# A change to a kernel

A Trainium2 kernel in raw Bass. Each change is traced through the code before it is run; then its result is given, and at the end why.

## The inputs

From the reference program:

~~~python
kernel_name = 'mk_early_fusion_d1_tok_img1024_r4_daef81'
~~~

The reference program's inputs, by name, type and shape:

~~~text
x: float32 [8, 1, 256, 256]
txt: float32 [8, 77, 256]
L0_attn_log_neg_real: float32 [64]
L0_attn_imag: float32 [64]
L0_attn_B_mat: float32 [64, 256]
L0_attn_C_mat: float32 [256, 64]
L0_attn_D: float32 [256]
L0_attn_gamma: float32 [256]
L0_attn_beta: float32 [256]
L0_ffn_gate_w: float32 [8, 256]
L0_ffn_gate_b: float32 [8]
L0_ffn_w1: float32 [8, 256, 1024]
L0_ffn_b1: float32 [8, 1024]
L0_ffn_w2: float32 [8, 1024, 256]
L0_ffn_b2: float32 [8, 256]
~~~

## The kernel

This version passes the check below. Parts that the changes do not touch are left out, as marked.

~~~python
from contextlib import ExitStack
import concourse.bass as bass
from concourse import mybir
F32, F16, BF16 = mybir.dt.float32, mybir.dt.float16, mybir.dt.bfloat16
I32, U32 = mybir.dt.int32, mybir.dt.uint32
ALU, ACT, AX = mybir.AluOpType, mybir.ActivationFunctionType, mybir.AxisListType
P = 128
BATCH, IMG, TXT, D = 8, 256, 77, 256
L = IMG + TXT
NTOK = BATCH * L
NTXT = BATCH * TXT
IMG_TILES = BATCH * IMG // P
TXT_TILES = -(-NTXT // P)
TXT_LAST = NTXT - (TXT_TILES - 1) * P
NT = IMG_TILES + TXT_TILES
STATE = 64
E, HID, TOPK = 8, 1024, 2
KD, KH = D // P, HID // P
SLOT_TILES = (TOPK * NTOK + E * (P - 1)) // P
ROWS = NTOK + P
MID = NTOK // 2
XW = D + E
# ... lines 23 to 36 left out
def build(nc, t, out):
    with ExitStack() as ctx:
        def sb(name, shape, dt=F32):
            return ctx.enter_context(nc.sbuf_tensor(name, shape, dt))
        def sem(name):
            return ctx.enter_context(nc.semaphore(name))
        w1_parts = sb("w1_parts", [P, E, 2, KD, HID], F16)
        w2_parts = sb("w2_parts", [P, E, KH, 2, D], F16)
        b1_cols = sb("b1_cols", [P, E, KH])
        b1_scaled = sb("b1_scaled", [P, E, KH])
        ident = sb("ident", [P, P])
# ... lines 48 to 55 left out
        def take(*shape, dt=F32, bytes_each=4):
            n = 1
            for k in shape:
                n *= k
            words = -(-n * bytes_each // 4)
            a = arena[:, cursor[0]:cursor[0] + words]
            cursor[0] += words
            assert cursor[0] <= ARENA, cursor[0]
            if dt != F32:
                a = a.bitcast(dt)
            if len(shape) == 1:
                return a
            names = "abcd"[:len(shape)]
            return a.rearrange(f"p ({' '.join(names)}) -> p {' '.join(names)}", **dict(zip(names, shape)))
        w1_buf = [take(KD, HID), w1_parts[:, E - 1].rearrange("p a k h -> p (a k h)").bitcast(F32)
                  .rearrange("p (k h) -> p k h", k=KD)]
        w2_buf = [take(KH, D), w2_parts[:, E - 1].rearrange("p k a o -> p (k a o)").bitcast(F32)
# ... lines 73 to 81 left out
        x_top = take(2, D + 1)
        x_below = take(2, D + 1)
        corner = take(2, 2, D)
        h = [take(2, D) for _ in range(3)]
        u = [take(2, D) for _ in range(3)]
        u_t = take(KD, 2, P)
        xn_t = take(KD, 2, P)
        h_txt = take(TXT_TILES, D)
        u_txt = take(TXT_TILES, D)
        u_t_txt = take(KD, TXT_TILES, P)
# ... lines 92 to 94 left out
        decay = take(L)
        drive = take(L)
        state = take(L)
        tables_end = cursor[0]
        turned = take(IMG)
        turned_txt = take(TXT_TILES * P)
# ... lines 101 to 107 stand in the diff
        zeros = take(XW)
        cursor[0] = tables_at
        cmp8 = take(SLOT_TILES, E)
        r_a, r_b, r_c = (take(NT, E) for _ in range(3))
        pick = [take(NT, E) for _ in range(2)]
        assert cursor[0] <= tables_end
# ... lines 114 to 117 left out
        h_act = [take(HID) for _ in range(2)]
        h_hi = [take(KH, P, dt=F16, bytes_each=2) for _ in range(2)]
        h_lo = [take(KH, P, dt=F16, bytes_each=2) for _ in range(2)]
        cursor[0] = max(cursor[0], 2 * NT * (P + SLOT_TILES) // 2)
        x_slot = [take(XW) for _ in range(X_RING)]
        x_hi = [take(KD, P, dt=F16, bytes_each=2) for _ in range(2)]
        x_lo = [take(KD, P, dt=F16, bytes_each=2) for _ in range(2)]
        y_slot = [take(D) for _ in range(2)]
        y_gated = [take(D) for _ in range(2)]
        b2_rows = take(E, D)
        iota_slot = sb("iota_slot", [P, P], F16)
        iota_tile = sb("iota_tile", [P, SLOT_TILES])
        token_val = sb("token_val", [P, NT])
        valid = sb("valid", [P, NT])
        prefix_w = sb("prefix_w", [P, P], BF16)
        ones_w = sb("ones_w", [P, P], BF16)
        picked = sb("picked", [P, E, NT], BF16)
        ones_f = sb("ones_f", [P, NT * E])
        desc = sb("desc", [P, E])
        pad_row = sb("pad_row", [P, 1])
        mv = sb("mv", [P, 3, NT, 2])
        rstd = sb("rstd", [P, 3, NT])
# ... lines 140 to 155 left out
        sin_t = state
        bank = [ctx.enter_context(nc.psum_tensor(f"bank{i}", [P, 512], F32)) for i in range(8)]
        ps_ut, ps_v, ps_xnt, ps_logit, ps_rank, ps_slot = (bank[i] for i in (0, 1, 3, 4, 5, 6))
        ps_y = [bank[2], bank[7]]
        ps_h = [[bank[0], bank[1]], [bank[2], bank[3]]]
# ... lines 161 to 167 stand in the diff
        v_step = sem("v_step")
        p_step = sem("p_step")
        a_step = sem("a_step")
        zeroed = sem("zeroed")
        txt_zeroed = sem("txt_zeroed")
        trig_in = sem("trig_in")
        trig_done = sem("trig_done")
        tables_done = sem("tables_done")
        diff_v, diff_p, abs_done, sum_done = sem("diff_v"), sem("diff_p"), sem("abs_done"), sem("sum_done")
        h_done = sem("h_done")
        stats_done = [sem(f"stats_done{i}") for i in range(3)]
        rstd_done = [sem(f"rstd_done{i}") for i in range(3)]
# ... lines 180 to 191 stand in the diff
        xnt_psum, xnt_done = sem("xnt_psum"), sem("xnt_done")
        logits_done = sem("logits_done")
        squares_done, max_all = sem("squares_done"), sem("max_all")
        b1_max = sem("b1_max")
        scale_done = sem("scale_done")
# ... lines 197 to 206 left out
        tile_onehot = sem("tile_onehot")
        x_here = [sem(f"x_here{i}") for i in range(X_RING)]
        x_turned = sem("x_turned")
        xhi_done, xlo_done = sem("xhi_done"), sem("xlo_done")
        mm1_done, relu_done, split_done = sem("mm1_done"), sem("relu_done"), sem("split_done")
# ... lines 212 to 218 stand in the diff
        for part, (k0, k1) in PARTS.items():
            BACKS[-(-min(k1 * P, NTXT) // TXT)].append(part)
        BACK = [g for step in sorted(BACKS) for g in BACKS[step]]
        FRONT = [TXTG] + list(range(BATCH))
        def group(g):
            if g == TXTG:
                return TXT_TILES, IMG_TILES, h_txt, u_txt
            if g in PARTS:
                k0, k1 = PARTS[g]
                return k1 - k0, IMG_TILES + k0, h_txt[:, k0:k1, :], u_txt[:, k0:k1, :]
            return 2, 2 * g, h[g % 3], u[g % 3]
        def f_no(g):
            return 1 if g in PARTS else FRONT.index(g) + 1
        def b_no(g):
            return BACK.index(g) + 1
        def segments(g):
            k0, k1 = PARTS[g]
            for k in range(k0, k1):
                for b in range(BATCH):
# ... lines 238 to 241 left out
        def wait_rows_out(eng):
            for i in range(3):
                eng.wait_ge(h1_out[i], 16 * len(range(i, BATCH, 3)))
                eng.wait_ge(xn_out[i], 16 * len(range(i, BATCH, 3)))
            eng.wait_ge(rest_out, 16 * (2 + 2 * N_SEG))
        def over_slots(x):
            return x.rearrange("p (a j) -> p a j", a=1).broadcast_to([P, NT, SLOT_TILES])
        def per_token(x):
            return x.rearrange("p (t a) -> p t a", a=1).broadcast_to([P, NT, SLOT_TILES])
        block = ctx.enter_context(nc.Block())
        @block.sync
        def _(sp):
            sp.dma_start(small[:, 0:16], t["cols"]).then_inc(cols_in, 16)
            def load_x(b):
                if b >= 1:
                    sp.wait_ge(diff_v, b)
                    sp.wait_ge(diff_p, b)
                sp.dma_start(x_top, t["x"][b, 0:IMG, :].rearrange("(k p) w -> p k w", p=P)).then_inc(x_in, 16)
                sp.dma_start(x_below, t["x"][b, 1:IMG + 1, :].rearrange("(k p) w -> p k w", p=P)).then_inc(x_in, 16)
# ... lines 261 to 267 left out
                if e >= 2:
                    sp.wait_ge(lo2_done, frees(e))
                sp.dma_start(w2_stage(e), t["w2"][e].rearrange("(k p) o -> p k o", p=P)).then_inc(w2_in[w_buf(e)], 16)
            load_x(0)
            sp.wait_ge(txt_zeroed, 1)
# ... lines 273 to 281 stand in the diff
            sp.dma_start(out[NTOK:ROWS, :], zeros[:, 0:D]).then_inc(rest_out, 16)
            sp.dma_start(xn_dram[NTOK:ROWS, :], zeros).then_inc(rest_out, 16)
            def store(g, dst, src, txt_src, ready, signal):
                sp.wait_ge(ready, b_no(g))
                if g in PARTS:
                    for k, p0, p1, row in segments(g):
                        sp.dma_start(dst[row:row + p1 - p0, 0:D], txt_src[p0:p1, k, :]).then_inc(rest_out, 16)
                else:
                    sp.dma_start(dst[L * g:L * g + IMG, 0:D].rearrange("(k p) d -> p k d", p=P),
                                 src(g)).then_inc(signal[g % len(signal)], 16)
            for step in range(BATCH + 2):
                if step + 2 < BATCH:
                    load_x(step + 2)
                for g in BACKS.get(step - 1, []):
# ... lines 296 to 300 left out
                for g in BACKS.get(step, []):
                    store(g, out, lambda b: h[b % 3], h_txt, h1_done, h1_out)
            sp.wait_ge(gates_done, 1)
            gates_at = xn_dram[0:NTOK, D:XW].rearrange("(b l) e -> b l e", b=BATCH)
            for b in range(BATCH):
# ... lines 306 to 310 left out
        def _(pool):
            G = nc.gpsimd
            n = [0]
            def link(ins):
                n[0] += 1
                ins.then_inc(p_step, 1)
                pool.wait_ge(p_step, n[0])
            def per_column(x, k):
                return x.rearrange("p (a d) -> p a d", a=1).broadcast_to([P, k, D])
            G.memset(h_txt[96:P, TXT_TILES - 1, :], 0.0).then_inc(txt_zeroed, 1)
            pool.wait_ge(txt_zeroed, 1)
            G.memset(zeros, 0.0).then_inc(zeroed, 1)
            pool.wait_ge(zeroed, 1)
            link(G.memset(turned_txt[:, NTXT:], 0.0))
            link(G.memset(mhalf[:, :], -0.5))
            def rstd_of(g, which, no):
                k, t0, _, _ = group(g)
                pool.wait_ge(stats_done[which], no)
                link(G.tensor_scalar(vpe[:, which, t0:t0 + k], mv[:, which, t0:t0 + k, 1], EPS, None, ALU.add))
                ins = G.tensor_tensor(rstd[:, which, t0:t0 + k], vpe[:, which, t0:t0 + k], mhalf[:, 0:k], ALU.pow)
                if which < 2:
                    ins.then_inc(rstd_done[which], 1)
                    return
                link(ins)
                link(G.tensor_scalar(vpe[:, which, t0:t0 + k], mv[:, which, t0:t0 + k, 0], -1.0, None, ALU.mult))
                G.tensor_tensor(shift[:, t0:t0 + k], vpe[:, which, t0:t0 + k], rstd[:, which, t0:t0 + k],
                                ALU.mult).then_inc(rstd_done[which], 1)
            def diffs(b):
                pool.wait_ge(x_in, 32 * (b + 1))
                if b >= 1:
                    pool.wait_ge(sum_done, b)
                G.tensor_tensor(corner[:, 1, :, :], x_below[:, :, 0:D], x_top[:, :, 1:D + 1],
                                ALU.subtract).then_inc(diff_p, 1)
            def sums(b):
                pool.wait_ge(abs_done, b + 1)
                if b >= 3:
# ... lines 347 to 357 stand in the diff
                G.tensor_tensor(hg, hg, per_column(beta_row, k), ALU.add).then_inc(beta_done, 1)
            def turn(b):
                pool.wait_ge(state_done, b + 1)
                if b >= 1:
                    pool.wait_ge(y_psum, b_no(b - 1))
# ... lines 363 to 372 stand in the diff
                    pool.wait_ge(b1_max, 1)
# ... lines 374 to 406 stand in the diff
                    largest(step + 1)
                if step == E - 1:
                    largest(E - 1)
            pool.wait_ge(consts2_in, 16 * N_CONST2)
            pool.wait_ge(tile_onehot, 1)
            k2 = slice(NT, 2 * NT)
            G.tensor_tensor(onehot_tile[:, k2, :], onehot_tile[:, k2, :], per_token(token_val[:, :]),
# ... lines 414 to 416 left out
            def gather_x(j, r):
                G.tensor_copy(token_index[:, r:r + 1], slot_token[:, bass.ds(j, 1)]).then_inc(x_idx, 1)
                pool.wait_ge(x_idx, j + 1)
                hold()
                G.indirect_dma_start(x_slot[r], None, xn_dram,
                                     bass.IndirectOffsetOnAxis(ap=token_index[:, r:r + 1], axis=0)
                                     ).then_inc(x_here[r], 16)
            def scatter(j, s, first=False):
                column = token_index[:, X_RING + s:X_RING + s + 1]
                G.tensor_copy(column, slot_token[:, bass.ds(j, 1)]).then_inc(y_idx, 1)
# ... lines 427 to 433 left out
                G.indirect_dma_start(out, bass.IndirectOffsetOnAxis(ap=column, axis=0),
# ... lines 435 to 441 left out
            pool.wait_ge(gates_out, 16 * (BATCH + N_SEG))
# ... lines 443 to 452 left out
        @block.scalar
        def _(act):
            A = nc.scalar
            n = [0]
            def link(ins):
# ... lines 458 to 476 stand in the diff
                A.activation(corner, corner, ACT.Abs).then_inc(abs_done, 1)
            def copy_ut_txt():
                for i in range(KD * 2):
                    kd, part = i // 2, i % 2
                    lo, hi_ = (0, 4) if part == 0 else (4, 5)
                    act.wait_ge(ut_txt, i + 1)
                    A.activation(u_t_txt[:, kd, lo:hi_, :], ps_ut[:, 0:(hi_ - lo) * P].rearrange(
                        "p (a c) -> p a c", c=P), ACT.Copy).then_inc(ut_txt_done, 1)
# ... lines 485 to 491 stand in the diff
                k, t0, hg, ug = group(g)
                act.wait_ge(rstd_done[2], b_no(g))
                for a in range(k):
                    ins = A.activation(ug[:, a, :], hg[:, a, :], ACT.Identity, bias=shift[:, t0 + a:t0 + a + 1],
                                       scale=rstd[:, 2, t0 + a:t0 + a + 1])
                ins.then_inc(xn_done, 1)
            def copy_xnt(g):
                k = group(g)[0]
                i = b_no(g)
# ... lines 501 to 503 left out
                src = ps_xnt[:, :].rearrange("p (k a c) -> p k a c", k=KD, a=2)
                A.activation(xn_t[:, :, 0:k, :], src[:, :, 0:k, :], ACT.Copy).then_inc(xnt_done, 1)
# ... lines 506 to 511 left out
                    act.wait_ge(w2_in[w_buf(e)], 16 * w_turn(e))
                    A.activation(w2_parts[:, e, :, 0, :], w2_stage(e), ACT.Square,
                                 accum_out=wmax[:, e, 1:2]).then_inc(squares_done, 1)
            def high1(e):
                act.wait_ge(scale_done, e + 1)
                A.activation(w1_parts[:, e, 0], w1_stage(e), ACT.Copy, scale=wsc[:, e, 0:1]).then_inc(hi1_done, 1)
# ... lines 518 to 523 stand in the diff
            copy_ut_txt()
# ... lines 525 to 533 stand in the diff
                if e is not None:
                    high2(e)
                for g in BACKS.get(step - 1, []):
                    copy_xnt(g)
                if sq is not None:
                    square_sums(sq, 0)
# ... lines 540 to 545 stand in the diff
            for g in PARTS:
                for k, p0, p1, row in segments(g):
                    act.dma_start(xn_dram[row:row + p1 - p0, D:XW], r_a[p0:p1, IMG_TILES + k, :]).then_inc(gates_out, 16)
            def hold():
                act.sem_inc(held, 1)
            def x_high(j, s):
                act.wait_ge(x_turned, j + 1)
                A.activation(x_hi[s], ps_x[s][:, 0:D].rearrange("p (k c) -> p k c", k=KD), ACT.Copy,
                             scale=X_SCALE).then_inc(xhi_done, 1)
            def relu(j, s, half, e):
                act.wait_ge(mm1_done, j * 2 + (half + 1))
                hold()
                for c in range(4 * half, 4 * half + 4):
                    ins = A.activation(h_act[s][:, c * P:(c + 1) * P],
                                       ps_h[s][half][:, (c % 4) * P:(c % 4 + 1) * P], ACT.Relu,
                                       bias=b1_scaled[:, bass.ds(e, 1), c], scale=hsc[:, 2, bass.ds(e, 1)])
                ins.then_inc(relu_done, 1)
# ... lines 563 to 579 left out
        def _(pe):
            def turn_txt():
                pe.wait_ge(u_done, 1)
                for i in range(KD * 2):
                    kd, part = i // 2, i % 2
# ... lines 585 to 587 left out
                    for k in range(lo, hi_):
                        ins = pe.transpose(ps_ut[:, (k - lo) * P:(k - lo + 1) * P], u_txt[:, k, kd * P:(kd + 1) * P],
                                           ident[:, :])
                    ins.then_inc(ut_txt, 1)
                pe.wait_ge(ut_txt_done, 2 * KD)
                pe.sem_inc(ut_psum, 1)
            def turn_u(b):
                pe.wait_ge(u_done, f_no(b))
                if b >= 1:
                    pe.wait_ge(ut_done, b)
                for kd in range(KD):
                    for a in range(2):
                        ins = pe.transpose(ps_ut[:, (2 * kd + a) * P:(2 * kd + a + 1) * P],
                                           u[b % 3][:, a, kd * P:(kd + 1) * P], ident[:, :])
                ins.then_inc(ut_psum, 1)
            def project_in(b):
# ... lines 604 to 606 left out
                for kd in range(KD):
                    pe.matmul(ps_v[:, 0:IMG], b_t[:, kd, :], u_t[:, kd, :, :].rearrange("p a c -> p (a c)"),
                              start=(kd == 0), stop=(kd == KD - 1))
                flat = u_t_txt.rearrange("p k a c -> p k (a c)")
                for kd in range(KD):
                    ins = pe.matmul(ps_v[:, IMG:L], b_t[:, kd, :], flat[:, kd, TXT * b:TXT * (b + 1)],
                                    start=(kd == 0), stop=(kd == KD - 1))
                ins.then_inc(v_psum, 1)
            def project_out(g):
                i = b_no(g) - 1
# ... lines 617 to 632 stand in the diff
                k, t0, _, xn = group(g)
                pe.wait_ge(xn_done, i)
                if i > 1:
                    pe.wait_ge(xnt_done, i - 1)
                for kd in range(KD):
                    for a in range(k):
                        ins = pe.transpose(ps_xnt[:, (2 * kd + a) * P:(2 * kd + a + 1) * P],
                                           xn[:, a, kd * P:(kd + 1) * P], ident[:, :])
                ins.then_inc(xnt_psum, 1)
                pe.wait_ge(xnt_done, i)
                for a in range(k):
                    for kd in range(KD):
                        ins = pe.matmul(ps_logit[:, (t0 + a) * E:(t0 + a + 1) * E], xn_t[:, kd, a, :], gate_t[:, kd, :],
                                        start=(kd == 0), stop=(kd == KD - 1))
                ins.then_inc(logits_done, 1)
            pe.wait_ge(consts_in, 16 * N_CONST)
            turn_txt()
            for step in range(BATCH + 2):
                if step < BATCH:
                    turn_u(step)
                    project_in(step)
                for g in BACKS.get(step - 1, []):
                    logits(g)
                for g in BACKS.get(step + 1, []):
                    project_out(g)
            pe.wait_ge(consts2_in, 16 * N_CONST2)
            pe.wait_ge(picked_done, 1)
            flat = picked[:, :, :].rearrange("p e t -> p (e t)")
            pe.matmul(ps_rank[:, 0:NT * E], prefix_w[:, :], flat, start=True, stop=True)
            pe.matmul(ps_rank[:, NT * E:2 * NT * E], ones_w[:, :], flat, start=True, stop=True).then_inc(rank_psum, 1)
            pe.wait_ge(onehots_done, 1)
            for k in range(2 * NT):
# ... lines 665 to 667 left out
                ins = pe.matmul(ps_slot[:, 0:SLOT_TILES], onehot_slot[:, k, :], onehot_tile[:, k, :],
                                start=(k == 0), stop=(k == 2 * NT - 1))
            ins.then_inc(slot_psum, 1)
            def turn_x(j, s, r, cycle):
                pe.wait_ge(x_here[r], cycle * 16 + 16)
                for kd in range(KD):
                    ins = pe.transpose(ps_x[s][:, kd * P:(kd + 1) * P], x_slot[r][:, kd * P:(kd + 1) * P], ident[:, :])
                ins.then_inc(x_turned, 1)
# ... lines 676 to 683 left out
            def chunk1(s, e, c):
                o = ps_h[s][c // 4][:, (c % 4) * P:(c % 4 + 1) * P]
                cols = slice(c * P, (c + 1) * P)
                for kd in range(KD):
                    hi_w = w1_parts[:, bass.ds(e, 1), 0, kd, cols].rearrange("p a c -> p (a c)")
                    lo_w = w1_parts[:, bass.ds(e, 1), 1, kd, cols].rearrange("p a c -> p (a c)")
                    pe.matmul(o, hi_w, x_hi[s][:, kd, :], start=(kd == 0), stop=False)
                    pe.matmul(o, hi_w, x_lo[s][:, kd, :], start=False, stop=False)
                    ins = pe.matmul(o, lo_w, x_hi[s][:, kd, :], start=False, stop=(kd == KD - 1))
                if c % 4 == 3:
                    ins.then_inc(mm1_done, 1)
            def start2(j, half):
                pe.wait_ge(split_done, j * 2 + (half + 1))
            def chunk2(s, e, c):
                both = w2_parts[:, bass.ds(e, 1), c, :, :].rearrange("p a k o -> p (a k o)")
                hi_w = w2_parts[:, bass.ds(e, 1), c, 0, :].rearrange("p a o -> p (a o)")
                pe.matmul(ps_out[s][:, 0:2 * D], h_hi[s][:, c, :], both, start=(c == 0), stop=False,
                          skip_group_check=True)
                ins = pe.matmul(ps_out[s][:, 0:D], h_lo[s][:, c, :], hi_w, start=False, stop=(c == KH - 1),
                                skip_group_check=True)
                if c == KH - 1:
                    ins.then_inc(mm2_done, 1)
# ... lines 706 to 749 left out
        def _(dve):
            V = nc.vector
            n = [0]
            def link(ins):
                n[0] += 1
                ins.then_inc(v_step, 1)
                dve.wait_ge(v_step, n[0])
            def col(i):
                return ssm[:, i:i + 1]
            dve.wait_ge(cols_in, 16)
            theta = small[:, 1:2]
            link(V.tensor_scalar(col(22), theta, 1.0 / TWO_PI, ROUND, ALU.mult, ALU.add))
            link(V.tensor_scalar(col(22), col(22), ROUND, None, ALU.subtract))
# ... lines 763 to 767 left out
            def stats(g, which, src):
                k, t0, _, _ = group(g)
                for a in range(k):
                    ins = V.bn_stats(bst[:, a, :], src[:, a, :])
                link(ins)
                for a in range(k):
                    ins = V.bn_aggr(mv[:, which, t0 + a, :], bst[:, a, :])
                ins.then_inc(stats_done[which], 1)
            def diffs(b):
                dve.wait_ge(x_in, 32 * (b + 1))
                if b >= 1:
                    dve.wait_ge(sum_done, b)
                V.tensor_tensor(corner[:, 0, :, :], x_top[:, :, 0:D], x_below[:, :, 1:D + 1],
                                ALU.subtract).then_inc(diff_v, 1)
# ... lines 782 to 785 left out
            def normalise(g, which, dst, src, signal, no):
                k, t0, _, _ = group(g)
                dve.wait_ge(rstd_done[which], no)
                for a in range(k):
                    ins = V.tensor_scalar(dst[:, a, :], src[:, a, :], mv[:, which, t0 + a, 0:1],
                                          rstd[:, which, t0 + a:t0 + a + 1], ALU.subtract, ALU.mult)
                ins.then_inc(signal, 1)
            def norm0(g):
                _, _, hg, ug = group(g)
                if g != TXTG and g >= 3:
# ... lines 796 to 817 stand in the diff
                dve.wait_ge(v_psum, b + 1)
                V.tensor_tensor(drive, ps_v[:, 0:L], in_table, ALU.mult).then_inc(drive_done, 1)
                dve.wait_ge(drive_done, b + 1)
                if b >= 1:
                    dve.wait_ge(turned_done, b)
                V.tensor_tensor_scan(state, decay, drive, 0.0, ALU.mult, ALU.add).then_inc(state_done, 1)
            def largest_b1():
                link(V.tensor_tensor(b1_scaled[:, :, :], b1_cols[:, :, :], b1_cols[:, :, :], ALU.mult))
                V.tensor_reduce(wmax[:, :, 2], b1_scaled[:, :, :], AX.X, ALU.max).then_inc(b1_max, 1)
# ... lines 827 to 833 left out
            def low1(e):
                dve.wait_ge(hi1_done, e + 1)
                V.scalar_tensor_tensor(w1_parts[:, e, 1], w1_stage(e), wsc[:, e, 0:1], w1_parts[:, e, 0],
                                       ALU.mult, ALU.subtract).then_inc(lo1_done, 1)
            def low2(e):
                dve.wait_ge(hi2_done, e + 1)
                V.scalar_tensor_tensor(w2_parts[:, e, :, 1, :], w2_stage(e), wsc[:, e, 1:2], w2_parts[:, e, :, 0, :],
                                       ALU.mult, ALU.subtract).then_inc(lo2_done, 1)
            def tables():
# ... lines 843 to 854 left out
                while m < L - 1:
# ... lines 856 to 868 left out
                    V.scalar_tensor_tensor(c1, c0, cm, s_sm, ALU.mult, ALU.subtract)
# ... lines 870 to 880 left out
                link(V.tensor_tensor(cr, cr, col(15), ALU.subtract))
# ... lines 882 to 891 left out
                link(V.scalar_tensor_tensor(q_, ci, top, q_, ALU.mult, ALU.subtract))
# ... lines 893 to 895 left out
                link(V.scalar_tensor_tensor(out_table, cos_t, top, out_table, ALU.mult, ALU.subtract))
                link(V.memset(decay, 1.0))
                V.tensor_scalar(decay, decay, r, None, ALU.mult).then_inc(tables_done, 1)
            def hidden_scales():
# ... lines 900 to 908 left out
                link(V.tensor_scalar(relu_scale, relu_scale, 1.0 / X_SCALE, None, ALU.mult))
                link(V.tensor_tensor(y_scale, bound, P2, ALU.mult))
                link(V.tensor_scalar(y_scale, y_scale, 2.0 ** -14, None, ALU.mult))
                link(V.tensor_tensor(b1_scaled[:, :, :], b1_cols[:, :, :],
                                     h_scale.rearrange("p (e a) -> p e a", a=1).broadcast_to([P, E, KH]), ALU.mult))
# ... lines 914 to 943 stand in the diff
                if step + 2 < BATCH:
                    diffs(step + 2)
                if step + 1 < E - 1:
                    scale(step + 1)
                if step == E - 1:
# ... lines 949 to 952 left out
            def over_e(x):
                return x.rearrange("p (t a) -> p t a", a=1).broadcast_to([P, NT, E])
            def over_t(x):
                return x.rearrange("p (a e) -> p a e", a=1).broadcast_to([P, NT, E])
            dve.wait_ge(consts2_in, 16 * N_CONST2)
            dve.wait_ge(logits_done, len(BACK))
            logit = ps_logit[:, 0:NT * E].rearrange("p (t e) -> p t e", e=E)
            link(V.tensor_tensor(r_a[:, :, :], logit, over_t(gateb_row), ALU.add))
            link(V.tensor_reduce(tr[0][:, :], r_a[:, :, :], AX.X, ALU.max))
            V.tensor_tensor(r_a[:, :, :], r_a[:, :, :], over_e(tr[0][:, :]), ALU.subtract).then_inc(shifted, 1)
# ... lines 963 to 966 left out
            for c in range(TOPK):
                src = r_b if c == 0 else r_c
                link(V.tensor_reduce(tr[0][:, :], src[:, :, :], AX.X, ALU.max))
                link(V.tensor_tensor(r_a[:, :, :], src[:, :, :], over_e(tr[0][:, :]), ALU.is_equal))
                link(V.tensor_tensor(r_a[:, :, :], r_a[:, :, :], over_t(desc[:, :]), ALU.mult))
# ... lines 972 to 977 left out
            V.tensor_tensor(picked[:, :, :].rearrange("p e t -> p t e"), r_c[:, :, :], over_e(valid[:, :]),
# ... lines 979 to 982 left out
            link(V.tensor_tensor_scan(cum, ones_f[:, :], total, 0.0, ALU.mult, ALU.add))
            link(V.tensor_tensor(before, cum, total, ALU.subtract))
# ... lines 985 to 987 left out
            link(V.tensor_tensor(count, cum_e[:, :, NT - 1], before_e[:, :, 0], ALU.subtract))
            link(V.tensor_scalar(tiles, count, 1.0 / P, 127.0 / 256.0, ALU.mult, ALU.add))
            link(V.tensor_scalar(tiles, tiles, ROUND, ROUND, ALU.add, ALU.subtract))
            link(V.tensor_tensor_scan(tiles_cum, ones_f[:, 0:E], tiles, 0.0, ALU.mult, ALU.add))
            link(V.tensor_tensor(base, tiles_cum, tiles, ALU.subtract))
            link(V.scalar_tensor_tensor(base, base, float(P), before_e[:, :, 0], ALU.mult, ALU.subtract))
# ... lines 994 to 1000 left out
            link(V.tensor_scalar(tile_f[:, :, :], tile_f[:, :, :], ROUND, ROUND, ALU.add, ALU.subtract))
            V.scalar_tensor_tensor(within_f[:, :, :], tile_f[:, :, :], -float(P), slot_f[:, :, :],
                                   ALU.mult, ALU.add)
            def slot_onehot(c):
                return V.tensor_tensor(onehot_slot[:, c * NT:(c + 1) * NT, :],
                                       iota_slot[:, :].rearrange("p (a r) -> p a r", a=1).broadcast_to([P, NT, P]),
                                       within_f[:, c, :].rearrange("p (t a) -> p t a", a=1).broadcast_to([P, NT, P]),
                                       ALU.is_equal)
            V.tensor_tensor(onehot_tile[:, NT:2 * NT, :], over_slots(iota_tile[:, :]), per_token(tile_f[:, 1, :]),
                            ALU.is_equal).then_inc(tile_onehot, 1)
            link(V.tensor_tensor(onehot_tile[:, 0:NT, :], over_slots(iota_tile[:, :]), per_token(tile_f[:, 0, :]),
                                 ALU.is_equal))
            V.tensor_tensor(onehot_tile[:, 0:NT, :], onehot_tile[:, 0:NT, :], per_token(token_val[:, :]), ALU.mult)
            slot_onehot(0).then_inc(onehots_done, 1)
            slot_onehot(1).then_inc(onehots_done, 1)
            link(V.tensor_tensor(cmp8, iota_tile[:, :].rearrange("p (t a) -> p t a", a=1)
                                 .broadcast_to([P, SLOT_TILES, E]),
                                 tiles_cum.rearrange("p (a e) -> p a e", a=1).broadcast_to([P, SLOT_TILES, E]),
# ... lines 1019 to 1034 left out
            link(V.tensor_scalar(is_pad, val, 0.0, pad_row[:, 0:1], ALU.is_equal, ALU.mult))
            link(V.scalar_tensor_tensor(tok, val, float(MID), is_pos, ALU.add, ALU.subtract))
            V.tensor_tensor(slot_token[:, :], tok, is_pad, ALU.add).then_inc(slots_done, 1)
            def x_low(j, s):
                dve.wait_ge(xhi_done, j + 1)
                V.scalar_tensor_tensor(x_lo[s], ps_x[s][:, 0:D].rearrange("p (k c) -> p k c", k=KD), X_SCALE, x_hi[s],
                                       ALU.mult, ALU.subtract).then_inc(xlo_done, 1)
            def split(j, s, half):
# ... lines 1043 to 1047 left out
                V.tensor_tensor(h_lo[s][:, k, :], a, h_hi[s][:, k, :], ALU.subtract).then_inc(split_done, 1)
            def scale_y(j, s, e):
                y_scale = hsc[:, 3, bass.ds(e, 1)]
                dve.wait_ge(mm2_done, j + 1)
                V.scalar_tensor_tensor(y_slot[s], ps_out[s][:, D:2 * D], y_scale,
# ... lines 1053 to 1055 left out
                V.scalar_tensor_tensor(y_slot[s], ps_out[s][:, 0:D], y_scale, y_slot[s],
                                       ALU.mult, ALU.add).then_inc(y_scaled, 1)
            def gate_y(j, s, r, e, early=False):
# ... lines 1059 to 1061 left out
                V.tensor_scalar(y_gated[s], y_slot[s], x_slot[r][:, bass.ds(e + D, 1)], None,
# ... lines 1063 to 1088 left out
def kernel(x, txt, L0_attn_log_neg_real, L0_attn_imag, L0_attn_B_mat, L0_attn_C_mat, L0_attn_D, L0_attn_gamma,
# ... lines 1090 to 1096 left out
    def rows(v):
        return np.broadcast_to(a(v).reshape(1, -1), (P, a(v).size)).copy()
# ... lines 1099 to 1112 left out
    ts = {
        "x": np.pad(a(x)[:, 0], ((0, 0), (0, 1), (0, 1))),
        "txt": a(txt).reshape(NTXT, D),
        "ident": np.eye(P, dtype=f),
        "cols": cols,
        "b1": a(L0_ffn_b1).reshape(E, KH, P).transpose(2, 0, 1).copy(),
        "b_t": np.concatenate([a(L0_attn_B_mat).T] * 2, 1).reshape(KD, P, P).transpose(1, 0, 2).copy(),
        "c_t": np.concatenate([a(L0_attn_C_mat).T] * 2, 0),
        "gate_t": a(L0_ffn_gate_w).T.reshape(KD, P, E).transpose(1, 0, 2).copy(),
        "d_row": rows(L0_attn_D), "gamma_row": rows(L0_attn_gamma), "beta_row": rows(L0_attn_beta),
        "gateb_row": rows(L0_ffn_gate_b),
        "ones_f": np.ones((P, NT * E), f),
        "iota_slot": rows(np.arange(P, dtype=np.float16)),
        "iota_tile": rows(np.arange(SLOT_TILES, dtype=f)),
        "token_val": np.where(real, np.where(tok < MID, tok - MID, tok - MID + 1), 0).astype(f),
        "valid": real.astype(f),
        "prefix_w": np.triu(np.ones((P, P)), 1).astype(ml_dtypes.bfloat16),
        "ones_w": np.ones((P, P), ml_dtypes.bfloat16),
        "desc": rows(np.arange(E, 0, -1, dtype=f)),
        "pad_row": (NTOK - MID + np.arange(P, dtype=f)).reshape(P, 1),
        "b2": rows(L0_ffn_b2).reshape(P, E, D),
# ... lines 1134 to 1139 left out
    out = nc.dram_tensor("out", (ROWS, D), F32, kind="ExternalOutput").ap()
    build(nc, aps, out)
    r = run_bass_kernel_spmd(nc, [{f"in_{k}": v for k, v in ts.items()}], core_ids=[0])
    return r.results[0]["out"][:NTOK].reshape(BATCH, L, D)
~~~

## The check

Each version is built for the chip and then run in the instruction-level simulator with its race detector on. The run must end, and the outputs must be finite and agree with the reference within bounds. A version can fail by a data race, a semaphore race, a deadlock, NaN or inf, wrong values, a read of memory that it has not written, or a refusal by the build. The simulator fills memory that was never written with NaN and refuses most reads of bytes that still belong to an earlier tile. The race detector takes semaphore waits and drains, with what follows from them, as order. Queue order serves between TensorE's matmuls and transposes, except in the row-tile case below; on another engine it does not order a compute instruction's write after an earlier compute instruction's read, whatever the distance. It also counts as data races, when nothing orders them, two engines on one PSUM bank and 32-partition quadrant, reads included; two matmuls from different row tiles of one tiling mode into one bank and quadrant; and two Pool instructions in which different Q7 cores both read or both write the same 16 partitions, the cores being counted from each operand's start partition. A wait on an engine's compute instruction covers its earlier compute instructions. Most reads of SBUF or PSUM bytes last written under another tensor's name are refused, padding included.

## Change 1, to the kernel above

~~~diff
--- before.py
+++ after.py
@@ -101,7 +101,7 @@
         b_t = take(KD, P)
         c_t = take(D)
         gate_t = take(KD, E)
-        d_row = take(D)
+        diag = take(KD, P)
         gamma_row = take(D)
         beta_row = take(D)
         gateb_row = take(E)
@@ -161,7 +161,8 @@
         ps_out = bank[4:6]
         ps_x = bank[6:8]
         xn_dram = nc.dram_tensor("xn_rows", [ROWS, XW], F32, kind="Internal").ap()
-        cols_in, consts_in, consts2_in = sem("cols_in"), sem("consts_in"), sem("consts2_in")
+        cols_in, consts_in = sem("cols_in"), sem("consts_in")
+        late_in, consts2_in = sem("late_in"), sem("consts2_in")
         txt_in = sem("txt_in")
         x_in = sem("x_in")
         w1_in, w2_in = ([sem(f"w{w}_in{i}") for i in range(2)] for w in (1, 2))
@@ -180,12 +181,12 @@
         u_done = sem("u_done")
         ut_txt, ut_txt_done = sem("ut_txt"), sem("ut_txt_done")
         ut_psum, ut_done = sem("ut_psum"), sem("ut_done")
-        skip_done = sem("skip_done")
+        diag_done = sem("diag_done")
         v_psum, state_done = sem("v_psum"), sem("state_done")
         drive_done = sem("drive_done")
         turned_done = sem("turned_done")
-        y_psum, sum2_done = sem("y_psum"), sem("sum2_done")
-        t_done, gamma_done, beta_done = sem("t_done"), sem("gamma_done"), sem("beta_done")
+        y_psum, y_read = sem("y_psum"), sem("y_read")
+        beta_done = sem("beta_done")
         h1_done, h1_out = sem("h1_done"), [sem(f"h1_out{i}") for i in range(3)]
         xn_done, xn_out = sem("xn_done"), [sem(f"xn_out{i}") for i in range(3)]
         rest_out = sem("rest_out")
@@ -212,7 +213,7 @@
         hi_done = sem("hi_done")
         mm2_done, y_half, y_scaled, y_done = sem("mm2_done"), sem("y_half"), sem("y_scaled"), sem("y_done")
         y_out = sem("y_out")
-        N_CONST, N_CONST2 = 8, 10
+        N_CONST, N_LATE, N_CONST2 = 4, 4, 10
         TXTG = "text"
         PARTS = {"t0": (0, 2), "t1": (2, 4), "t2": (4, 5)}
         BACKS = {b + 1: [b] for b in range(BATCH)}
@@ -273,9 +274,9 @@
             sp.dma_start(h_txt[:, 0:TXT_TILES - 1, :],
                          t["txt"][0:(TXT_TILES - 1) * P].rearrange("(k p) d -> p k d", p=P)).then_inc(txt_in, 16)
             sp.dma_start(h_txt[0:TXT_LAST, TXT_TILES - 1, :], t["txt"][(TXT_TILES - 1) * P:NTXT]).then_inc(txt_in, 16)
+            load_x(1)
             load_w1(0)
             load_w2(0)
-            load_x(1)
             load_w1(1)
             load_w2(1)
             sp.wait_ge(zeroed, 1)
@@ -347,11 +348,6 @@
                     pool.wait_ge(h1_out[b % 3], 16 * (b // 3))
                     pool.wait_ge(xn_done, b_no(b - 3))
                 G.tensor_tensor(h[b % 3], corner[:, 0, :, :], corner[:, 1, :, :], ALU.add).then_inc(sum_done, 1)
-            def skip(g):
-                k, _, _, ug = group(g)
-                pool.wait_ge(u_done, f_no(g))
-                pool.wait_ge(ut_psum, f_no(g))
-                G.tensor_tensor(ug, ug, per_column(d_row, k), ALU.mult).then_inc(skip_done, 1)
             def add_beta(g):
                 k, _, hg, _ = group(g)
                 pool.wait_ge(u_done, f_no(g))
@@ -363,10 +359,6 @@
                 link(G.tensor_tensor(turned, state[:, 0:IMG], out_table[:, 0:IMG], ALU.mult))
                 G.tensor_tensor(turned_txt[:, TXT * b:TXT * (b + 1)], state[:, IMG:L], out_table[:, IMG:L],
                                 ALU.mult).then_inc(turned_done, 1)
-            def gamma(g):
-                k, _, _, ug = group(g)
-                pool.wait_ge(t_done, b_no(g))
-                G.tensor_tensor(ug, ug, per_column(gamma_row, k), ALU.mult).then_inc(gamma_done, 1)
             def largest(e):
                 pool.wait_ge(squares_done, 2 * (e + 1))
                 if e == 0:
@@ -374,33 +366,31 @@
                 G.partition_all_reduce(wmax_all[:, e, :], wmax[:, e, :], P,
                                        bass.bass_isa.ReduceOp.max).then_inc(max_all, 1)
             diffs(0)
+            sums(0)
+            rstd_of(TXTG, 0, 1)
+            diffs(1)
+            rstd_of(0, 0, 2)
             pool.wait_ge(consts_in, 16 * N_CONST)
-            link(G.tensor_scalar(d_row, d_row, 1.0, None, ALU.add))
-            sums(0)
-            diffs(1)
-            rstd_of(TXTG, 0, 1)
-            rstd_of(0, 0, 2)
+            flat_diag = diag.rearrange("p k c -> p (k c)")
+            link(G.tensor_scalar(flat_diag, flat_diag, 1.0, None, ALU.add))
+            G.tensor_tensor(diag, diag, ident[:, :].rearrange("p (a c) -> p a c", a=1).broadcast_to([P, KD, P]),
+                            ALU.mult).then_inc(diag_done, 1)
             largest(0)
-            skip(TXTG)
             add_beta(TXTG)
             for step in range(BATCH + 1):
                 front, backs = step < BATCH, BACKS.get(step, [])
                 if front:
-                    skip(step)
+                    add_beta(step)
                 for g in backs:
                     rstd_of(g, 1, b_no(g))
-                if front:
-                    add_beta(step)
+                if step + 1 < BATCH:
+                    sums(step + 1)
                 for g in backs:
-                    gamma(g)
+                    rstd_of(g, 2, b_no(g))
                 if front:
                     turn(step)
-                if step + 1 < BATCH:
-                    sums(step + 1)
                 if step + 2 < BATCH:
                     diffs(step + 2)
-                for g in backs:
-                    rstd_of(g, 2, b_no(g))
                 if step + 1 < BATCH:
                     rstd_of(step + 1, 0, f_no(step + 1))
                 if step + 1 < E - 1:
@@ -458,19 +448,20 @@
                 n[0] += 1
                 ins.then_inc(a_step, 1)
                 act.wait_ge(a_step, n[0])
+            for name, dst in (("ident", ident[:, :]), ("b_t", b_t), ("d_row", diag.rearrange("p k c -> p (k c)")),
+                              ("beta_row", beta_row)):
+                act.dma_start(dst, t[name]).then_inc(consts_in, 16)
             act.wait_ge(trig_in, 1)
             link(A.activation(ssm[:, 0:1], small[:, 0:1], ACT.Exp))
             link(A.activation(ssm[:, 1:2], ssm[:, 0:1], ACT.Exp, scale=-1.0))
             link(A.activation(ssm[:, 2:3], ssm[:, 20:21], ACT.Sin))
             A.activation(ssm[:, 3:4], ssm[:, 21:22], ACT.Sin).then_inc(trig_done, 1)
-            for name, dst in (("ident", ident[:, :]), ("d_row", d_row), ("b1", b1_cols[:, :, :]), ("b_t", b_t),
-                              ("c_t", c_t), ("beta_row", beta_row), ("gamma_row", gamma_row), ("gate_t", gate_t)):
-                act.dma_start(dst, t[name]).then_inc(consts_in, 16)
-            for name, dst in (("gateb_row", gateb_row), ("iota_slot", iota_slot[:, :]), ("iota_tile", iota_tile[:, :]),
-                              ("token_val", token_val[:, :]), ("valid", valid[:, :]), ("prefix_w", prefix_w[:, :]),
-                              ("ones_w", ones_w[:, :]), ("desc", desc[:, :]), ("pad_row", pad_row[:, :]),
-                              ("ones_f", ones_f[:, :])):
-                act.dma_start(dst, t[name]).then_inc(consts2_in, 16)
+            def load_routing_constants():
+                for name, dst in (("gateb_row", gateb_row), ("iota_slot", iota_slot[:, :]),
+                                  ("iota_tile", iota_tile[:, :]), ("token_val", token_val[:, :]),
+                                  ("valid", valid[:, :]), ("prefix_w", prefix_w[:, :]), ("ones_w", ones_w[:, :]),
+                                  ("desc", desc[:, :]), ("pad_row", pad_row[:, :]), ("ones_f", ones_f[:, :])):
+                    act.dma_start(dst, t[name]).then_inc(consts2_in, 16)
             def absolute(b):
                 act.wait_ge(diff_v, b + 1)
                 act.wait_ge(diff_p, b + 1)
@@ -485,7 +476,7 @@
             def copy_ut(b):
                 act.wait_ge(ut_psum, f_no(b))
                 if b >= 1:
-                    act.wait_ge(v_psum, b)
+                    act.wait_ge(y_psum, b_no(b - 1))
                 A.activation(u_t, ps_ut[:, :].rearrange("p (k a c) -> p k a c", k=KD, a=2),
                              ACT.Copy).then_inc(ut_done, 1)
             def normalise3(g):
@@ -518,6 +509,8 @@
             def high2(e):
                 A.activation(w2_parts[:, e, :, 0, :], w2_stage(e), ACT.Copy, scale=wsc[:, e, 1:2]).then_inc(hi2_done, 1)
             absolute(0)
+            for name, dst in (("b1", b1_cols[:, :, :]), ("c_t", c_t), ("gamma_row", gamma_row), ("gate_t", gate_t)):
+                act.dma_start(dst, t[name]).then_inc(late_in, 16)
             square_sums(0, 0)
             square_sums(0, 1)
             absolute(1)
@@ -525,9 +518,11 @@
             for step in range(BATCH + 2):
                 e = step if step < E - 1 else E - 1 if step == BATCH else None
                 sq = step + 1 if step + 1 < E - 1 else E - 1 if step == E - 1 else None
+                if step == 0:
+                    copy_ut(0)
                 if e is not None:
                     high1(e)
-                if step < BATCH:
+                if 0 < step < BATCH:
                     copy_ut(step)
                 for g in BACKS.get(step - 1, []):
                     normalise3(g)
@@ -540,6 +535,8 @@
                     square_sums(sq, 1)
                 if step + 2 < BATCH:
                     absolute(step + 2)
+                if step == 2:
+                    load_routing_constants()
             act.wait_ge(shifted, 1)
             A.activation(r_b, r_a, ACT.Exp).then_inc(exped, 1)
             act.wait_ge(gates_done, 1)
@@ -617,16 +614,22 @@
                 k = group(g)[0]
                 if g in PARTS:
                     k0, k1 = PARTS[g]
-                    src = turned_txt[:, k0 * P:k1 * P]
+                    src, u_src = turned_txt[:, k0 * P:k1 * P], u_t_txt[:, :, k0:k1, :]
                     pe.wait_ge(turned_done, -(-min(k1 * P, NTXT) // TXT))
                 else:
-                    src = turned
+                    src, u_src = turned, u_t
                     pe.wait_ge(turned_done, g + 1)
+                if i == 0:
+                    pe.wait_ge(diag_done, 1)
+                    pe.wait_ge(late_in, 16 * N_LATE)
                 if i >= 2:
-                    pe.wait_ge(sum2_done, i - 1)
+                    pe.wait_ge(y_read, i - 1)
                 for a in range(k):
-                    ins = pe.matmul(ps_y[i % 2][:, a * D:(a + 1) * D], src[:, a * P:(a + 1) * P], c_t,
-                                    start=True, stop=True)
+                    pe.matmul(ps_y[i % 2][:, a * D:(a + 1) * D], src[:, a * P:(a + 1) * P], c_t,
+                              start=True, stop=False, skip_group_check=True)
+                    for kd in range(KD):
+                        ins = pe.matmul(ps_y[i % 2][:, a * D + kd * P:a * D + (kd + 1) * P], u_src[:, kd, a, :],
+                                        diag[:, kd, :], start=False, stop=(kd == KD - 1), skip_group_check=True)
                 ins.then_inc(y_psum, 1)
             def logits(g):
                 i = b_no(g)
@@ -796,22 +799,25 @@
                     dve.wait_ge(xn_out[g % 3], 16 * (g // 3))
                     dve.wait_ge(xnt_psum, b_no(g - 3))
                 normalise(g, 0, ug, hg, u_done, f_no(g))
-            def norm1(g):
-                ug = group(g)[3]
-                normalise(g, 1, ug, ug, t_done, b_no(g))
-            def add_y(g):
-                k, _, _, ug = group(g)
-                dve.wait_ge(skip_done, f_no(g))
+            def centre(g):
+                k, t0, _, ug = group(g)
                 dve.wait_ge(y_psum, b_no(g))
-                V.tensor_tensor(ug, ug, ps_y[(b_no(g) - 1) % 2][:, 0:k * D].rearrange("p (a d) -> p a d", d=D),
-                                ALU.add).then_inc(sum2_done, 1)
-                dve.wait_ge(sum2_done, b_no(g))
-                stats(g, 1, ug)
+                x = ps_y[(b_no(g) - 1) % 2][:, 0:k * D].rearrange("p (a d) -> p a d", d=D)
+                stats(g, 1, x)
+                dve.wait_ge(stats_done[1], b_no(g))
+                for a in range(k):
+                    ins = V.scalar_tensor_tensor(ug[:, a, :], x[:, a, :], mv[:, 1, t0 + a, 0:1], gamma_row,
+                                                 ALU.subtract, ALU.mult)
+                ins.then_inc(y_read, 1)
             def add_h(g):
-                _, _, hg, ug = group(g)
-                dve.wait_ge(gamma_done, b_no(g))
+                k, t0, hg, ug = group(g)
+                dve.wait_ge(rstd_done[1], b_no(g))
                 dve.wait_ge(beta_done, f_no(g))
-                V.tensor_tensor(hg, hg, ug, ALU.add).then_inc(h1_done, 1)
+                dve.wait_ge(y_read, b_no(g))
+                for a in range(k):
+                    ins = V.scalar_tensor_tensor(hg[:, a, :], ug[:, a, :], rstd[:, 1, t0 + a:t0 + a + 1], hg[:, a, :],
+                                                 ALU.mult, ALU.add)
+                ins.then_inc(h1_done, 1)
                 dve.wait_ge(h1_done, b_no(g))
                 stats(g, 2, hg)
             def recur(b):
@@ -914,30 +920,30 @@
             diffs(0)
             dve.wait_ge(txt_in, 32)
             stats(TXTG, 0, h_txt)
-            tables()
-            dve.wait_ge(consts_in, 16 * N_CONST)
-            largest_b1()
             limit(0)
             stats(0, 0, h[0])
             diffs(1)
             norm0(TXTG)
+            norm0(0)
+            tables()
+            dve.wait_ge(late_in, 16 * N_LATE)
+            largest_b1()
+            recur(0)
             scale(0)
             for step in range(BATCH + 1):
-                front, backs = step < BATCH, BACKS.get(step, [])
-                if front:
+                backs = BACKS.get(step, [])
+                if 0 < step < BATCH:
                     norm0(step)
                 for g in backs:
-                    add_y(g)
+                    centre(g)
                 if step < E - 1:
                     low1(step)
                 for g in backs:
-                    norm1(g)
-                if front:
+                    add_h(g)
+                if 0 < step < BATCH:
                     recur(step)
                 if step < E - 1:
                     low2(step)
-                for g in backs:
-                    add_h(g)
                 if step + 1 < BATCH:
                     limit(step + 1)
                     stats(step + 1, 0, h[(step + 1) % 3])
~~~

### Trace

1. The diff in order.
- `d_row` (256 words) becomes `diag` (KD·P = 2·128 = 256 words).
- Semaphores: `late_in`, `diag_done`, `y_read` arrive; `skip_done`, `sum2_done`, `t_done`, `gamma_done` go. N_CONST 8→4, N_LATE = 4.
- SP: `load_x(1)` moves before the weight loads.
- Pool: `skip` and `gamma` go; `diag` is built; `sums` and `rstd_of(g, 2)` come earlier.
- ACT: constants are split into `consts_in`, `late_in` and a step-2 `load_routing_constants`; `copy_ut` waits on `y_psum`; `copy_ut(0)` precedes `high1(0)`.
- PE: `project_out` adds `u_src`×`diag` into ps_y (banks 2, 7).
- DVE: `centre` reads ps_y; `add_h` scales by rstd; `tables`, `norm0(0)` and `recur(0)` are reordered.

2. Group numbering. Part ends 256, 512 and 616 over 77 give steps 4, 7 and 8. BACK = 0,1,2,3,t0,4,5,6,t1,7,t2, so b_no is 1,2,3,4,5,6,7,8,9,10,11. f_no(text)=1, f_no(b)=b+2.

3. Is the algebra kept? The host `d_row` repeats D on every partition. Pool adds 1 and multiplies by broadcast `ident`: diag[p,kd,c] = (D[128kd+c]+1)·[p=c]. u_t[p,kd,a,token] = u[token,128kd+p], so the product is u·(1+D) in columns a·D+kd·128, as `skip` computed. Then (x−mean)·gamma·rstd + (h+beta) equals the old chain. Values agree up to rounding.

4. Does accumulation survive in one bank? For a=0, `start=True` covers columns 0:256 and the two kd matmuls add into 0:128 and 128:256. For a=1, `start=True` clears the whole bank's bits but not its data, as the Trainium skill's PSUM page states; half 0 is already complete and never added to again. Columns 0:128 get no `stop`, but that flag has no observable effect by the same page, and `skip_group_check=True` is given. Closes.

5. Are the new operands legal? `centre` has one PSUM tensor (`x`), SBUF `gamma_row` and a [P,1] scalar; `bn_stats` has one PSUM input. The VectorE limit is one PSUM tensor input. Pool touches only SBUF `diag` and `ident`. `add_h` has two SBUF inputs both from partition 0.

6. Who writes the new reads first? Pool takes `consts_in` 64 before touching `diag`, `ident`, `beta_row`. PE takes `consts_in` for `ident` and `b_t`, then `diag_done` 1 and `late_in` 64 before the first use of `c_t` and `diag`; `gate_t` comes later on PE. DVE takes `late_in` before `largest_b1` and every `centre`. All four DMAs of each group are counted in full, so no partial count is relied on. Every printed consumer of a routing constant comes after `consts2_in` 160.

7. Can `u_t` be overwritten while `project_out(b-1)` reads it? `copy_ut(b)` has `act.wait_ge(y_psum, b_no(b - 1))`. For b=1 this is 1, for b=4 it is 4, for b=7 it is 8. That increment is on project_out(b−1)'s last matmul, later on PE than project_in(b−1). `u_t_txt` is written once and PE waited `ut_txt_done` for it.

8. Can `centre` overwrite `ug` under the transposes? `turn_u(g)` (or `turn_txt`) precedes `project_out(g)` on PE and DVE waits `y_psum` b_no(g). norm0's own write is covered through `u_done`. Then `add_h` waits `y_read`, `beta_done` and `rstd_done[1]`. ACT's `normalise3` writes `ug` only after `rstd_done[2]`, which follows the stats after `h1_done`. norm0(g≥3) still waits `xn_out` and `xnt_psum`.

9. ps_y reuse. Index i waits `y_read` i−1, the reader of index i−2 in the same bank. `y_read` sits on the last read of `centre`, after its `bn_stats`. At i=4 (t0) it needs 3, centre(2), DVE step 3; at i=10 (t2) it needs 9, centre(t1), DVE step 7, whose own `y_psum` 9 comes from PE step 6. No cycle and no bank overlap.

10. Does `bst` suffer write-after-read on DVE? centre(3) waits `stats_done[1]` 4 before centre(t0) writes `bst`. In `add_h`, the `h1_done` wait covers the earlier `bn_aggr`. centre at step b follows norm0's `rstd_done[0]` wait, itself after `stats_done`; at step 8 recur(7)'s `drive_done` wait serves. Before the loop stats(text), limit(0), stats(0) are adjacent. The body of `limit` is left out; the unchanged loop has the same sequence add_h's stats, (low2 formerly before), limit, stats. No printed line shows a fault there.

11. Does `tables` after norm0 clobber anything? Its scratch is mostly left out; the printed alias is `sin_t = state`, and recur(0) writes `state` afterwards. The final `decay` write is covered by the link in `largest_b1` before the scan reads it. No printed alias reaches u or h.

12. Startup deadlock? DVE needs sums(0), rstd_of(text) and rstd_of(0), all before Pool's `largest(0)`; diffs(1) is issued on both engines ahead of them being needed. DVE `largest_b1` then frees `largest(0)`. recur(0) needs `v_psum` 1, hence copy_ut(0), which ACT runs before `high1(0)` waits for `scale_done`. scale(0) follows recur(0). Had copy_ut(0) stayed after high1(0) a cycle would exist; `if step == 0: copy_ut(0)` breaks it. SP's load_x(1) needs only diffs(0) on both engines.

13. Middle trip, step 4. Pool: add_beta(4), rstd for 3 and t0, then sums(5), which waits `xn_done` b_no(2)=3 and `h1_out` of 2. normalise3(2) ran on ACT step 4 after high1(4) and copy_ut(4). copy_ut(4) needs norm0(4), from rstd_of(4,0) in Pool step 3, and `y_psum` 4, from turn(3) in Pool step 3. Neither needs Pool step 4. `abs_done` 6 comes from diffs(5), issued in step 3. Then rstd_of(3,2) needs add_h(3), whose rstd_done[1] was issued before sums; low1(4) needs only high1(4). limit(5) needs sums(5). No cycle.

14. Last trip, step 8: centre and add_h for 7 and t2 with `y_psum` 10 and 11 from PE step 7. logits(7) and logits(t2) come on PE step 9, and DVE waits `logits_done` 11. Work behind `logits_done` is therefore ordered after PE's reads of `diag` and `u_t_txt`.

15. Weighing: no fault follows from the printed lines. The riskiest new access is project_out's read of `u_t` against the next `copy_ut`, closed by `act.wait_ge(y_psum, b_no(b - 1))`. The residual doubt is the hidden `limit` and the scratch of `tables`. The forecast is a pass.

Verdict before the run: it passes the check (chance of passing: 85 in 100).

### Result

The version passed the check.

## Why change 1 passed

A near version deadlocked:

~~~text
DeadlockException: Deadlock detected!
simulate(): machine quiescent with 42 timeline(s) still parked — deadlock:
  core 0 I-1208: parked on SemWait { wait: SyncWait { sync_type: semaphore, id: 157, ant_name: Some("scale_done"), wait_mode: sem_ge_imm, wait_value: Some(1), wait_reg: None }, receive_overhead_ns: 8 }
  core 0 I-13001: parked on SemWait { wait: SyncWait { sync_type: semaphore, id: 135, ant_name: Some("v_psum"), wait_mode: sem_ge_imm, wait_value: Some(1), wait_reg: None }, receive_overhead_ns: 7 }
[cut]
~~~

From that version to this one:

~~~diff
--- before.py
+++ after.py
@@ -519,7 +519,9 @@
                 e = step if step < E - 1 else E - 1 if step == BATCH else None
                 sq = step + 1 if step + 1 < E - 1 else E - 1 if step == E - 1 else None
+                if step == 0:
+                    copy_ut(0)
                 if e is not None:
                     high1(e)
-                if step < BATCH:
+                if 0 < step < BATCH:
                     copy_ut(step)
                 for g in BACKS.get(step - 1, []):
~~~

The easiest place to break was the start. DVE now runs `recur(0)` before `scale(0)`, and `recur` begins with `dve.wait_ge(v_psum, b + 1)`. On ACT, `high1(0)` begins with `act.wait_ge(scale_done, e + 1)`. PE's `project_in(0)`, which ends in `ins.then_inc(v_psum, 1)`, multiplies by `u_t`, and `copy_ut(0)` writes `u_t`. So `copy_ut(0)` must stand ahead of `high1(0)` on ACT; `if step == 0:` with `copy_ut(0)` puts it there.

The near version had the order reversed. Its message shows one instruction parked on `scale_done` at 1 and another on `v_psum` at 1: likely `high1(0)` and the first access of `recur(0)`; the message names no engine. ACT waits for `scale(0)`, which stands behind `recur(0)` on DVE, which waits for the projection, which needs the copy standing behind `high1(0)`. The PE wait inside `project_in` is left out of the print.

The deciding rule comes from the code and the message: an engine passes its waits in program order, so a cycle through `copy_ut(0)` never opens. Before this change `scale(0)` preceded the loop that held `recur(0)`, so the old order on ACT was safe. The wider accumulation and the reuse of `u_t` hold too: `act.wait_ge(y_psum, b_no(b - 1))` keeps the copy behind the last reader.

The trace in hindsight. The forecast was right. Step 12 decided it: it named the cycle through `high1(0)` and the line that breaks it, which the near run then showed. Recounted: `b_no` runs 1 to 11, `consts2_in` reaches 160, `late_in` 64, and the `y_read` waits are 3 for t0 and 9 for t2. Steps 10 and 11 leaned on the left-out `limit` and most of `tables`, and step 12 on the unprinted wait inside `project_in`. The pass settles, in the simulator, the doubt about `limit` and the scratch of `tables`; a chip was not run.

To carry over. When work is moved ahead on one engine, as `recur(0)` before `scale(0)` here, follow each of its waits back through the other engines' program order and check that no producer stands behind a wait on the work just overtaken.
